# A change to a kernel

A Trainium2 kernel in raw Bass. Each change is traced through the code before it is run; then its result is given, and at the end why.

## The inputs

The reference program's inputs, by name, type and shape:

~~~text
x: float32 [2, 1024, 256]
ctx_1024: float32 [2, 77, 256]
L0_xattn_W_attn: float32 [256, 768]
L0_xattn_b_attn: float32 [768]
L0_xattn_W_proj: float32 [256, 256]
L0_xattn_b_proj: float32 [256]
L0_ffn_W_fc: float32 [1024, 256]
L0_ffn_ln_w: float32 [1024]
L0_ffn_ln_b: float32 [1024]
L0_ffn_W_proj: float32 [256, 1024]
~~~

## The kernel

This version passes the check below. Parts that the changes do not touch are left out, as marked.

~~~python
from contextlib import ExitStack
import concourse.bass as bass
from concourse import mybir
F32 = mybir.dt.float32
BF16 = mybir.dt.bfloat16
F16 = mybir.dt.float16
ALU = mybir.AluOpType
ACT = mybir.ActivationFunctionType
AX = mybir.AxisListType
B, T, D = 2, 1024, 256
MEM = 77
NH, HD = 16, 16
H = 1024
P = 128
KD = D // P
HG = 4
GB = NH // HG
NG = B * GB
S = MEM + T
KB = -(-S // P)
LAST = S - (KB - 1) * P
SP = 1104
CH = 512
NC = B * T // CH
CB = T // CH
TT = CH // P
HJ = H // P
LN_EPS = 1e-5
TERN_EPS = 1e-6
BIG = -1e30
LOWEST = -3.0e38
PAIRS = [(0, 0), (0, 1), (0, 2), (1, 0), (1, 1), (2, 0)]
KR = len(PAIRS) * HD
KM = KR + 3
BLOCKS = [[0, 3, 1, 2, 4], [0, 7, 1, 6, 2, 5, 3, 4, 8]]
STEPS = []
for _c in range(CB):
# ... lines 38 to 41 left out
NS = len(STEPS)
CEND = [max(s for s, st in enumerate(STEPS) if st[0] == c) for c in range(CB)]
DIAG = []
for _c, _j, _col, _tok, _w in STEPS:
    _a, _b = max(_tok, _j * P - MEM), min(_tok + _w, _j * P - MEM + P)
    DIAG.append((_a - _tok, _b - _a) if _b > _a else None)
NDIAG = sum(d is not None for d in DIAG)
UNITS = []
for _c in range(CB):
    _u = []
    for _i in range(_c * TT, (_c + 1) * TT):
        _n = MEM + P * (_i + 1)
        _u += [(_i, _s, _s * CH, min(CH, _n - _s * CH)) for _s in range(-(-_n // CH))]
    _u.sort(key=lambda u: u[3])
    _steps = sorted((n for n, st in enumerate(STEPS) if st[0] == _c), key=lambda n: (-STEPS[n][4], n))
    _steps.remove(CEND[_c])
    _mine = dict(zip(_steps, _u[1:])) | {CEND[_c]: _u[0]}
    UNITS += [_mine[n] for n in sorted(_mine)]
NU = len(UNITS)
assert NU == NS
UA = sum(u[0] < TT for u in UNITS)
MSLOTS = max(u[1] for u in UNITS) + 1
LOADS = len(PAIRS)
PRIME, DMA_PRIME = 1, 16
PB = 4
LAG = 2
def build(nc, x, ctx_in, w_attn, b_attn, w_proj, b_proj, w_fc, ln_w, ln_b, w_out, out):
    q_scr = nc.dram_tensor("q_scr", [NG, HG, HD, 3, T], BF16).ap()
    k_scr = nc.dram_tensor("k_scr", [NG, HG, HD, 3, SP], BF16).ap()
    v_scr = nc.dram_tensor("v_scr", [NG, KB * P, 2 * HG * HD], F32).ap()
    y_scr = nc.dram_tensor("y_scr", [B, GB, P, T], F32).ap()
    m_scr = nc.dram_tensor("m_scr", [3, HG * TT, P], BF16).ap()
# ... lines 74 to 78 left out
    with ExitStack() as es:
        def sb(name, shape, dt=F32):
            return es.enter_context(nc.sbuf_tensor(name, shape, dt))
        def sem(name):
            return es.enter_context(nc.semaphore(name))
        def sems(name, n):
            return [sem(f"{name}{i}") for i in range(n)]
        ps = es.enter_context(nc.psum_tensor("ps", [P, 8, CH], F32))
        ident = sb("ident", [P, P])
        identh = sb("identh", [P, P], BF16)
# ... lines 89 to 104 left out
        stq_m = [sb(f"stq_m{i}", [P, HG, T], BF16) for i in range(2)]
        stk_m = [sb(f"stk_m{i}", [P, HG, SP], BF16) for i in range(2)]
        stq_e = [sb(f"stq_e{i}", [P, HG, T], BF16) for i in range(2)]
        stk_e = [sb(f"stk_e{i}", [P, HG, SP], BF16) for i in range(2)]
        vst = [sb(f"vst{i}", [P, KB, HG, 2 * HD]) for i in range(2)]
        probs = [sb(f"probs{i}", [P, HG, CH]) for i in range(PB)]
        window = sb("window", [P, S], BF16)
        junk = [sb(f"junk{i}", [P, CH], BF16) for i in range(2)]
        mpart = [sb(f"mpart{i}", [P, HG, TT, MSLOTS]) for i in range(CB)]
        negm = sb("negm", [P, HG * TT])
        mres = sb("mres", [P, HG * TT])
        mparts = sb("mparts", [P, 3, HG * TT], BF16)
        mrows = sb("mrows", [3 * HG * TT, P], BF16)
# ... lines 118 to 145 left out
        def room(t, first, shape, dt=F32):
            v = t[:, :, :].rearrange("p a b -> p (a b)").bitcast(F32)
            a, b = shape
            words = a * b // (1 if dt == F32 else 2)
            v = v[:, first:first + words]
            return (v if dt == F32 else v.bitcast(dt)).rearrange("p (a b) -> p a b", b=b)
# ... lines 152 to 173 left out
        dve_w, dve_a, dve_b, pool_own = sem("dve_w"), sem("dve_a"), sem("dve_b"), sem("pool_own")
# ... lines 175 to 186 left out
        m_ld = sems("m_ld", 2)
        e_ld = sems("e_ld", 2)
        vs_ld = sems("vs_ld", 2)
        mx_full, mx_read = sems("mx_full", 2), sems("mx_read", 2)
        mp_ready, mt_full, mr_ready = sem("mp_ready"), sem("mt_full"), sem("mr_ready")
        mr_st, mr_ld = sem("mr_st"), sem("mr_ld")
        sc_full, pr_ready, sel_ready = sems("sc_full", 2), sems("pr_ready", 2), sems("sel_ready", 2)
        pv_done = sem("pv_done")
# ... lines 195 to 198 left out
        pj_full, x2_ready, dve_x, x2c_ready = sem("pj_full"), sem("x2_ready"), sem("dve_x"), sem("x2c_ready")
# ... lines 200 to 204 left out
        XT = ps[:, 0:2, :]
        QK = [ps[:, 2, :], ps[:, 3, :], ps[:, 6, :], ps[:, 7, :]]
        VV = [ps[:, 4, 0:D], ps[:, 5, 0:D]]
        CT = ps[:, 6, 0:B * KD * MEM]
        WT = [ps[:, 6, :].bitcast(F16), ps[:, 7, :].bitcast(F16)]
        CC = [ps[:, 0, 0:D], ps[:, 1, 0:D]]
        SC = [ps[:, 0:2, :], ps[:, 2:4, :]]
        MX = [ps[:, 4, :], ps[:, 5, :]]
        ACC = ps[:, 6, :]
        MT = ps[0:3 * HG * TT, 7, 0:P // 2].bitcast(BF16)
        YT = [ps[:, 0:2, :], ps[:, 2:4, :]]
        AT, LN = ps[:, 0:2, :], ps[:, 2:4, :]
        FC = [ps[:, 4, :], ps[:, 5, :]]
        FO = ps[:, 6:8, :]
        block = es.enter_context(nc.Block())
        def not_first(n):
            return not isinstance(n, int) or n > 0
        def prime(eng, value, *signals):
            for signal in signals:
                eng.sem_inc(signal, value)
        def wait_apart(eng, signal, count):
            if not isinstance(count, int):
                count = eng.to_reg(count)
            eng.wait_ge(const_ready, 6)
            eng.wait_ge(signal, count)
        def wait_all(eng, *waits):
            waits = [(sig, count if isinstance(count, int) else eng.to_reg(count)) for sig, count in waits]
            for signal, count in waits:
                eng.wait_ge(signal, count)
        def occ(i, off):
            return i + off // 2
        @block.sync
        def _(sp):
            prime(sp, PRIME, *sc_full)
            def load_x(n):
                if not_first(n):
                    sp.wait_ge(xn_ready, TT * n)
                sp.dma_start(x_a[:, :, :], x_ch[n]).then_inc(x_ld, 16)
# ... lines 243 to 246 left out
            sp.dma_start(bqk[:, :], b_attn[0:2 * D].rearrange("(m p) -> p m", p=P),
                         allow_slow_non_contiguous=True).then_inc(qkvw_ld, 16)
            sp.dma_start(bv[:, :], b_attn[2 * D:3 * D].partition_broadcast(P)).then_inc(qkvw_ld, 16)
            sp.dma_start(raw_fc, w_fc.rearrange("(p j) d -> p j d", j=HJ)).then_inc(fc_ld, 16)
# ... lines 251 to 265 left out
            v_tiles = v_st_view[:, MEM:S].rearrange("b (c i p) g d -> b c i p g d", i=TT, p=P)
            def store_chunk(n, more):
                for m in range(2 * KD):
                    sp.wait_ge(p3_ready, 2 * KD * n + m + 1)
                    dst = (q_tiles if m < KD else k_tiles)[n // CB, n % CB, m % KD]
                    sp.dma_start(dst, parts[m][:, :, :]).then_inc(qk_st[m], 16)
                    if m == 1 and more:
                        load_x(n + 2)
                for tt in range(TT):
                    sp.wait_ge(v_ready, TT * n + tt + 1)
                    sp.dma_start(v_tiles[n // CB, n % CB, tt],
                                 vtile[:, tt, :, :].rearrange("p (g h) d -> p g (h d)", g=GB)).then_inc(v_st[tt], 16)
            def stored(chunks):
                for done in qk_st + v_st:
                    sp.wait_ge(done, 16 * chunks)
            def load_stack(q_dst, k_dst, g, done):
                for r, (qa, ka) in enumerate(PAIRS):
                    rows = slice(r * HD, (r + 1) * HD)
                    sp.dma_start(q_dst[rows, :, :], q_scr[g, :, :, qa, :].rearrange("h d t -> d h t")).then_inc(done, 16)
                    sp.dma_start(k_dst[rows, :, 0:S], k_scr[g, :, :, ka, 0:S].rearrange("h d t -> d h t"))\
                        .then_inc(done, 16)
            def load_values(v_dst, g, done):
                sp.dma_start(v_dst[:, 0:KB - 1, :, :].rearrange("p j h d -> p j (h d)"),
                             v_scr[g, 0:(KB - 1) * P, :].rearrange("(j p) d -> p j d", p=P)).then_inc(done, 16)
                sp.dma_start(v_dst[0:LAST, KB - 1, :, :].rearrange("p h d -> p (h d)"),
                             v_scr[g, (KB - 1) * P:S, :]).then_inc(done, 16)
            def copy_stack(par, loads, *before):
                wait_all(sp, *before, (m_ld[par], 16 * 2 * LOADS * loads))
                sp.dma_start(stq_e[par][0:KR, :, :], stq_m[par][0:KR, :, :]).then_inc(e_ld[par], 16)
                sp.dma_start(stk_e[par][0:KR, :, 0:S], stk_m[par][0:KR, :, 0:S]).then_inc(e_ld[par], 16)
            def place_max_rows(par, c, q):
                sp.wait_ge(mr_ready, q + 1)
                sp.dma_start(m_scr.rearrange("a r t -> (a r) t"), mrows[:, :]).then_inc(mr_st, 16)
                sp.wait_ge(mr_st, 16 * q + 16)
                sp.dma_start(stq_e[par][KR:KM, :, c * CH:(c + 1) * CH],
                             m_scr.rearrange("a (h i) t -> a h (i t)", h=HG)).then_inc(mr_ld, 16)
            with sp.Fori(0, NC - 2) as n:
                store_chunk(n, True)
# ... lines 304 to 311 left out
            load_values(vst[0], 0, vs_ld[0])
            copy_stack(0, 1)
            stored(NC)
            place_max_rows(0, 0, 0)
            def slot(i, u, more_m, more_e):
                g = 2 * i + u
                place_max_rows(u, 1, 2 * g + 1)
                if more_e:
                    copy_stack(1 - u, occ(i, u + 1) + 1, (sc_full[1], PRIME + NS * g))
                if more_m:
                    wait_all(sp, (mx_full[1], 2 * NU * (g + 1)), (e_ld[u], 16 * 2 * (i + 1)))
                    load_stack(stq_m[u], stk_m[u], g + 2, m_ld[u])
                if more_e:
                    sp.wait_ge(pv_done, PB + NS * g)
                    load_values(vst[1 - u], g + 1, vs_ld[1 - u])
                sp.wait_ge(y_ready[0], PRIME + g + 1)
                sp.dma_start(y_scr[g // GB, g % GB, :, 0:CH], ystage[0][:, :]).then_inc(y_st[0], 16)
                if more_e:
                    place_max_rows(1 - u, 0, 2 * g + 2)
                sp.wait_ge(y_ready[1], PRIME + g + 1)
                sp.dma_start(y_scr[g // GB, g % GB, :, CH:T], ystage[1][:, :]).then_inc(y_st[1], 16)
            with sp.Fori(0, NG // 2 - 1) as i:
                slot(i, 0, True, True)
# ... lines 335 to 337 left out
            for c in range(CB):
                sp.wait_ge(y_st[c], DMA_PRIME + 16 * NG)
            y_ch = y_scr.rearrange("b g p (c t) -> b c p g t", c=CB)
            def load(n):
                if not_first(n):
                    sp.wait_ge(yt_full, 2 * n)
                sp.dma_start(yraw[:, :, :], y_ch[n // CB, n % CB]).then_inc(c_ld, 16)
                if not_first(n):
                    sp.wait_ge(xb_ready, n)
                sp.dma_start(x_a[:, :, :], x_ch[n]).then_inc(x3_ld, 16)
            def store(n):
                sp.wait_ge(o_ready, TT * n + TT)
                sp.dma_start(out_ch[n], o_t[:, :, :]).then_inc(o_st, 16)
# ... lines 351 to 359 left out
        def _(pool):
# ... lines 361 to 381 left out
            def token_deviations(n):
                pool.wait_ge(ve_ready, n + 1)
                pool.tensor_tensor(rs[:, :], ve[:, :], nhalf[:, :], ALU.pow).then_inc(rs_ready, 1)
            def third_parts(n):
                for m in range(2 * KD):
                    pool.wait_ge(p2_ready, 2 * KD * n + m + 1)
                    pool.tensor_tensor(parts[m][:, 2, :], resid[m][:, :], parts[m][:, 1, :],
                                       ALU.subtract).then_inc(p3_ready, 1)
# ... lines 390 to 400 left out
            def slot(i, u):
                g = 2 * i + u
                for s, (c, j, col, tok, w) in enumerate(STEPS):
                    if DIAG[s] is None:
                        continue
                    a, dw = DIAG[s]
                    rows = P if j < KB - 1 else LAST
                    for k in range(2):
                        wait_apart(pool, pr_ready[k], PRIME + NS * g + s + 1)
                        part = probs[(NS * u + s) % PB][0:rows, 2 * k:2 * k + 2, a:a + dw]
                        pool.affine_select(out=part, in_=part, compare_op=ALU.is_ge, fill=0.0,
                                           base=tok + a + MEM - P * j, pattern=[[0, 2], [1, dw]],
                                           channel_multiplier=-1).then_inc(sel_ready[k], 1)
# ... lines 414 to 418 left out
            def with_bias(n):
                pool.wait_ge(x3_ld, 16 * n + 16)
                if not_first(n):
                    pool.wait_ge(x2_ready, 2 * n)
                pool.tensor_tensor(xb[:, :, :], x_a[:, :, :],
                                   bpr[:, :].rearrange("p (o d) -> p o d", o=1).to_broadcast([P, TT, D]),
                                   ALU.add).then_inc(xb_ready, 1)
            def deviations(n):
                pool.wait_ge(ve3, n + 1)
                pool.tensor_tensor(rs[:, :], ve[:, :], nhalf[:, :], ALU.pow).then_inc(rs3, 1)
            def hidden_deviations(n, pair):
                pool.wait_ge(ve4, 2 * n + pair + 1)
                pool.tensor_tensor(rs_h[pair][:, :], ve_h[pair][:, :], nhalf[:, 0:2], ALU.pow).then_inc(rs4, 1)
            def squares(n):
                for j in range(HG):
                    pool.wait_ge(gel_ready, HJ * n + j + 1)
                    pool.tensor_tensor(sq[0][:, j, :], gel[j], gel[j], ALU.mult).then_inc(sq_ready[0], 1)
            def with_c2(n):
                if not_first(n):
                    pool.wait_ge(o_ready, TT * n)
                pool.tensor_tensor(x2c[:, :, :], x2[:, :, :],
                                   c2[:, :].rearrange("p (o d) -> p o d", o=1).to_broadcast([P, TT, D]),
                                   ALU.add).then_inc(x2c_ready, 1)
# ... lines 442 to 455 left out
        def _(act):
# ... lines 457 to 460 left out
            def turned_chunk(n):
                act.wait_ge(xT_full, n + 1)
                if not_first(n):
                    act.wait_ge(v_full, TT * n)
                for k in range(KD):
                    act.activation(xnT[:, k, :], XT[:, k, :], ACT.Copy).then_inc(xT_evac, 1)
            def first_parts(n):
                for m in range(2 * KD):
                    act.wait_ge(qk_full, 2 * KD * n + m + 1)
                    if not_first(n):
                        act.wait_ge(qk_st[m], 16 * n)
                    act.activation(parts[m][:, 0, :], QK[m], ACT.Identity, bias=bqk[:, m:m + 1]).then_inc(p1_ready, 1)
# ... lines 473 to 489 left out
            def slot(i, u):
                g = 2 * i + u
                def save(c):
                    act.wait_ge(pv_done, PB + NS * g + CEND[c] + 1)
                    act.wait_ge(y_st[c], DMA_PRIME + 16 * g)
                    act.activation(ystage[c][:, :], ACC, ACT.Copy).then_inc(y_ready[c], 1)
                for s, (c, j, col, tok, w) in enumerate(STEPS):
                    rows = P if j < KB - 1 else LAST
                    for k in range(2):
                        act.wait_ge(sc_full[k], PRIME + NS * g + s + 1)
                        act.wait_ge(pv_done, NS * g + s + 1)
                        act.activation(probs[(NS * u + s) % PB][0:rows, 2 * k:2 * k + 2, 0:w], SC[k][0:rows, :, 0:w],
                                       ACT.Exp, scale=HD ** -0.5).then_inc(pr_ready[k], 1)
                    if s == CEND[0] + LAG:
                        save(0)
                save(1)
# ... lines 506 to 508 left out
            with act.Fori(0, NC) as n:
# ... lines 510 to 518 left out
                for j in range(HG, HJ):
                    act.wait_ge(gel_ready, HJ * n + j + 1)
                    act.activation(sq[1][:, j % HG, :], gel[j], ACT.Square).then_inc(sq_ready[1], 1)
        @block.vector
        def _(dve):
            prime(dve, DMA_PRIME, o_st)
            own = [0]
            def chain(ins, signal=dve_w):
                own[0] += 1
                ins.then_inc(signal, 1)
                dve.wait_ge(signal, own[0])
            for par in range(2):
                dve.memset(stk_e[par][KR:KM, :, :], 1.0).then_inc(ones_ready, 1)
            dve.wait_ge(ctx_ld, 16 * B)
            dve.tensor_copy(vctx[:, :, :, 0:HD], ctx_t[:, :, :].rearrange("p b (h d) -> p b h d", d=HD))\
# ... lines 534 to 538 left out
            def token_statistics(n):
                dve.wait_ge(x_ld, 16 * n + 16)
                for tt in range(TT):
                    dve.bn_stats(stats[:, tt, :], x_a[:, tt, :]).then_inc(dve_a, 1)
                wait_apart(dve, dve_a, 2 * TT * n + TT)
                for tt in range(TT):
                    dve.bn_aggr(mv[:, tt, :], stats[:, tt, :]).then_inc(dve_a, 1)
                dve.wait_ge(dve_a, 2 * TT * n + 2 * TT)
                dve.tensor_scalar(ve[:, :], mv[:, :, 1], LN_EPS, None, ALU.add).then_inc(ve_ready, 1)
            def normalise_tokens(n):
                dve.wait_ge(rs_ready, n + 1)
                if not_first(n):
                    dve.wait_ge(xT_full, n)
                for tt in range(TT):
                    dve.tensor_scalar(xn[:, tt, :], x_a[:, tt, :], mv[:, tt, 0:1], rs[:, tt:tt + 1],
                                      ALU.subtract, ALU.mult).then_inc(xn_ready, 1)
            def second_parts(n, tiles):
                for m in tiles:
                    dve.wait_ge(p1_ready, 2 * KD * n + m + 1)
                    if not_first(n):
                        dve.wait_ge(p3_ready, 2 * KD * (n - 1) + m + 1)
                    dve.scalar_tensor_tensor(resid[m][:, :], QK[m], bqk[:, m:m + 1], parts[m][:, 0, :],
                                             ALU.add, ALU.subtract).then_inc(r_ready, 1)
                    dve.wait_ge(r_ready, 2 * KD * n + m + 1)
                    dve.tensor_copy(parts[m][:, 1, :], resid[m][:, :]).then_inc(p2_ready, 1)
            def value_tiles(n):
                for tt in range(TT):
                    dve.wait_ge(v_full, TT * n + tt + 1)
                    if not_first(n):
                        dve.wait_ge(v_st[tt], 16 * n)
                    dve.tensor_tensor(vtile[:, tt, :, 0:HD], VV[tt % 2].rearrange("p (h d) -> p h d", d=HD),
                                      bv[:, :].rearrange("p (h d) -> p h d", d=HD), ALU.add).then_inc(v_ready, 1)
            def absolute_sums():
                dve.wait_ge(fc_ld, 16)
                dve.tensor_reduce(gam[:, 0:1], raw_fc, AX.XY, ALU.add, apply_absolute_value=True).then_inc(abs_ready, 1)
                dve.wait_ge(wo_ld, 16)
                dve.tensor_reduce(gam[:, 1:2], raw_out, AX.XY, ALU.add, apply_absolute_value=True)\
                    .then_inc(abs_ready, 1)
            def ternarise():
                dve.wait_ge(gam_full, 1)
                chain(dve.tensor_scalar(gam[:, 2:4], VV[0][:, 0:2], TERN_EPS, 0.5, ALU.add, ALU.mult))
                chain(dve.tensor_scalar(gam[:, 4:6], gam[:, 2:4], -1.0, None, ALU.mult))
                for which, (raw, dst) in enumerate(((raw_fc, tern_fcv), (raw_out, tern_outv))):
                    r2 = raw.rearrange("p a b -> p (a b)")
                    chain(dve.tensor_scalar(tern_a, r2, gam[:, 4 + which:5 + which], None, ALU.is_lt))
                    dve.scalar_tensor_tensor(dst.rearrange("p a b -> p (a b)"), r2, gam[:, 2 + which:3 + which],
                                             tern_a, ALU.is_gt, ALU.subtract).then_inc(tern_ready, 1)
                    dve.wait_ge(tern_ready, which + 1)
            token_statistics(0)
            normalise_tokens(0)
# ... lines 589 to 605 left out
            def unit(G, nu):
                qi, slot_, key, w = UNITS[nu]
                c, ti = qi // TT, qi % TT
                start = S - (MEM + P * (qi + 1)) + key
                for h in range(HG):
                    use = 2 * NU * G + 2 * nu + h // 2
                    wait_apart(dve, mx_full[h % 2], use + 1)
                    dve.tensor_tensor_reduce(junk[h % 2][:, 0:w], MX[h % 2][:, 0:w], window[:, start:start + w], 1.0, LOWEST,
                                             ALU.add, ALU.max, mpart[c][:, h, ti, slot_:slot_ + 1])\
                        .then_inc(mx_read[h % 2], 1)
            def split_max(G, c):
                q = CB * G + c
                done = 2 * NU * G + 2 * (UA if c == 0 else NU)
                dve.wait_ge(mx_read[0], done)
                dve.wait_ge(mx_read[1], done)
                dve.tensor_reduce(negm[:, :], mpart[c][:, :, :, :], AX.X, ALU.max, negate=True).then_inc(dve_b, 1)
                dve.wait_ge(dve_b, 4 * q + 1)
                dve.wait_ge(mt_full, q)
                dve.tensor_copy(mparts[:, 0, :], negm[:, :]).then_inc(dve_b, 1)
                dve.wait_ge(dve_b, 4 * q + 2)
                dve.tensor_tensor(mres[:, :], negm[:, :], mparts[:, 0, :], ALU.subtract).then_inc(dve_b, 1)
                dve.wait_ge(dve_b, 4 * q + 3)
                dve.tensor_copy(mparts[:, 1, :], mres[:, :]).then_inc(dve_b, 1)
                dve.wait_ge(dve_b, 4 * q + 4)
                dve.tensor_tensor(mparts[:, 2, :], mres[:, :], mparts[:, 1, :], ALU.subtract).then_inc(mp_ready, 1)
            def rows_out(q):
                dve.wait_ge(mt_full, q + 1)
                dve.wait_ge(mr_st, 16 * q)
                dve.tensor_copy(mrows[:, :], MT).then_inc(mr_ready, 1)
            def max_pass(G, first_rows):
                for nu in range(NU):
                    unit(G, nu)
                    if nu == 0 and first_rows is not None:
                        rows_out(first_rows)
                    if nu == UA - 1:
                        split_max(G, 0)
                    if nu == UA + 1:
                        rows_out(CB * G)
                split_max(G, 1)
            dve.wait_ge(const_ready, 6)
            dve.wait_ge(ones_ready, 6)
            max_pass(0, None)
            with dve.Fori(0, NG // 2 - 1) as i:
                for u in range(2):
                    max_pass(2 * i + u + 1, CB * (2 * i + u) + 1)
            max_pass(NG - 1, CB * (NG - 2) + 1)
            rows_out(CB * (NG - 1) + 1)
            def normalise(n):
                for pair in range(2):
                    tiles = slice(2 * pair, 2 * pair + 2)
                    dve.wait_ge(yt_full, 2 * n + pair + 1)
                    y4 = YT[pair].rearrange("p t (h r) -> p (t h) r", r=2 * HD)
                    dve.reciprocal(rden[pair][:, :], y4[:, :, HD]).then_inc(dve_y, 1)
                    dve.wait_ge(dve_y, 2 * n + pair + 1)
                    dve.tensor_tensor(yn[:, tiles, :].rearrange("p t (h d) -> p (t h) d", d=HD), y4[:, :, 0:HD],
                                      rden[pair][:, :].rearrange("p (h o) -> p h o", o=1).to_broadcast([P, 2 * NH, HD]),
                                      ALU.mult).then_inc(yn_ready, 1)
            def second_norm(n):
# ... lines 664 to 666 left out
                for pair in range(2):
                    tiles = slice(2 * pair, 2 * pair + 2)
                    dve.wait_ge(pj_full, 2 * n + pair + 1)
                    dve.tensor_tensor(x2[:, tiles, :], FC[pair].rearrange("p (t d) -> p t d", d=D), xb[:, tiles, :],
                                      ALU.add).then_inc(x2_ready, 1)
                    dve.wait_ge(x2_ready, 2 * n + pair + 1)
                    for tt in range(2 * pair, 2 * pair + 2):
                        dve.bn_stats(stats[:, tt, :], x2[:, tt, :]).then_inc(dve_x, 1)
                wait_apart(dve, dve_x, 2 * TT * n + TT)
                for tt in range(TT):
                    dve.bn_aggr(mv[:, tt, :], stats[:, tt, :]).then_inc(dve_x, 1)
                dve.wait_ge(dve_x, 2 * TT * n + 2 * TT)
                dve.tensor_scalar(ve[:, :], mv[:, :, 1], LN_EPS, None, ALU.add).then_inc(ve3, 1)
                dve.wait_ge(rs3, n + 1)
                for tt in range(TT):
                    dve.tensor_scalar(xn[:, tt, :], x2[:, tt, :], mv[:, tt, 0:1], rs[:, tt:tt + 1],
                                      ALU.subtract, ALU.mult).then_inc(xn3, 1)
            def low_parts(n):
                for k in range(KD):
                    dve.wait_ge(hi_ready, KD * n + k + 1)
                    dve.tensor_tensor(lo[:, k, :], LN[:, k, :], hi[:, k, :], ALU.subtract).then_inc(lo_ready, 1)
            def sum_squares(n, half):
                dve.wait_ge(sq_ready[half], HG * n + HG)
                dve.tensor_reduce((ssq, ssq2)[half][:, :], sq[half][:, :, :].rearrange("p j t -> p t j"), AX.X,
                                  ALU.add).then_inc(ssq_ready, 1)
            def finish(n, pair):
                if pair == 0:
# ... lines 694 to 700 left out
                dve.scalar_tensor_tensor(t1[:, 0, :], c1[:, :], moments[pair][:, 0, 0:1], FO[:, 0, 0:D],
                                         ALU.mult, ALU.add).then_inc(dve_e, 1)
                dve.wait_ge(dve_e, own_base + 2)
                dve.scalar_tensor_tensor(ve_h[pair][:, :], moments[pair][:, :, 1], LN_EPS, msq[pair][:, :],
# ... lines 705 to 731 left out
        def _(pe):
# ... lines 733 to 741 left out
            def turn_chunk(n):
                for tt in range(TT):
                    pe.wait_ge(xn_ready, TT * n + tt + 1)
                    for k in range(KD):
                        ins = pe.transpose(XT[:, k, tt * P:(tt + 1) * P], xn[:, tt, k * P:(k + 1) * P], ident[:, :])
                ins.then_inc(xT_full, 1)
            def queries_keys(n):
                pe.wait_ge(xT_evac, KD * n + KD)
                for m in range(2 * KD):
                    if not_first(n):
                        pe.wait_ge(r_ready, 2 * KD * (n - 1) + m + 1)
                    for k in range(KD):
                        ins = pe.matmul(QK[m], wqkv[:, k, m * P:(m + 1) * P], xnT[:, k, :],
                                        start=(k == 0), stop=(k == KD - 1))
                    ins.then_inc(qk_full, 1)
            def values(n, tiles):
                for tt in tiles:
                    if not_first(n) or tt >= 2:
                        pe.wait_ge(v_ready, TT * n + tt - 1)
                    for k in range(KD):
                        ins = pe.matmul(VV[tt % 2], xnT[:, k, tt * P:(tt + 1) * P], wqkv[:, k, 2 * D:3 * D],
                                        start=(k == 0), stop=(k == KD - 1))
                    ins.then_inc(v_full, 1)
            def turn_weights():
                for r in range(2 * KD):
                    k = r % KD
                    pe.wait_ge(tern_ready, 1 + (r >= KD))
                    if r < 2:
                        pe.wait_ge(r_ready, 2 * KD)
                    else:
                        pe.wait_ge(wt_read, r - 1)
                    for j in range(HJ):
                        src = tern_fcv[:, j, k * P:(k + 1) * P] if r < KD else tern_outv[:, k, j:H:HJ]
                        ins = pe.transpose(WT[r % 2][:, j * P:(j + 1) * P], src, identt[:, :])
                    ins.then_inc(wt_full, 1)
            def fold_norm():
                pe.wait_ge(w2_ready, 2)
                for which in range(2):
                    for j in range(HJ):
                        lhs, rhs = (ones[:, :], w2[:, j, 0:D]) if which == 0 else (lnb_wide[:, j, :], wT[:, j, :])
                        ins = pe.matmul(CC[which], lhs, rhs, start=(j == 0), stop=(j == HJ - 1))
                    ins.then_inc(cc_full, 1)
# ... lines 784 to 786 left out
            pe.wait_ge(abs_ready, 2)
            pe.matmul(VV[0][:, 0:2], mean_w[:, :], gam[:, 0:2], start=True, stop=True).then_inc(gam_full, 1)
            turn_weights()
            values(0, range(TT))
# ... lines 791 to 794 left out
                turn_chunk(n + 1)
            queries_keys(NC - 1)
            values(NC - 1, range(TT))
            def max_heads(G, par, nu, heads):
                qi, slot_, key, w = UNITS[nu]
                for h in heads:
                    use = 2 * NU * G + 2 * nu + h // 2
                    pe.wait_ge(mx_read[h % 2], use)
                    ins = pe.matmul(MX[h % 2][:, 0:w], stq_m[par][0:KR, h, qi * P:(qi + 1) * P],
                                    stk_m[par][0:KR, h, key:key + w], start=True, stop=True)
                    ins.then_inc(mx_full[h % 2], 1)
            def turn_rows(q):
                pe.wait_ge(mr_ready, q)
                wait_apart(pe, mp_ready, q + 1)
                pe.transpose(MT, mparts[:, :, :].rearrange("p a r -> p (a r)"), identh[:, :]).then_inc(mt_full, 1)
            def slot(i, u, more):
                g = 2 * i + u
                pe.wait_ge(e_ld[u], 16 * 2 * (i + 1))
                pe.wait_ge(vs_ld[u], 16 * 2 * (i + 1))
                if more:
                    pe.wait_ge(m_ld[1 - u], 16 * 2 * LOADS * (occ(i, u + 1) + 1))
                def pv(s):
                    c, j, col, tok, w = STEPS[s]
                    rows = P if j < KB - 1 else LAST
                    if j == 0:
                        pe.wait_ge(y_ready[1 - c], PRIME + g + c)
                    for h in range(HG):
                        if h % 2 == 0:
                            if DIAG[s] is None:
                                pe.wait_ge(pr_ready[h // 2], PRIME + NS * g + s + 1)
                            else:
                                done = sum(d is not None for d in DIAG[:s + 1])
                                pe.wait_ge(sel_ready[h // 2], NDIAG * g + done)
                        ins = pe.matmul(ACC[32 * h:32 * h + 32, col:col + w], vst[u][0:rows, j, h, :],
                                        probs[(NS * u + s) % PB][0:rows, h, 0:w], start=(j == 0),
                                        stop=(s == CEND[c]), skip_group_check=True)
                    ins.then_inc(pv_done, 1)
                for s, (c, j, col, tok, w) in enumerate(STEPS):
                    rows = P if j < KB - 1 else LAST
                    if j == 0:
                        pe.wait_ge(mr_ld, 16 * (CB * g + c + 1))
                    for k in range(2):
                        pe.wait_ge(pr_ready[k], PRIME + NS * g + s)
                        for h in (2 * k, 2 * k + 1):
                            ins = pe.matmul(SC[k][0:rows, h % 2, 0:w], stk_e[u][0:KM, h, j * P:j * P + rows],
                                            stq_e[u][0:KM, h, tok:tok + w], start=True, stop=True)
                        ins.then_inc(sc_full[k], 1)
                        if k == 1 and s >= LAG:
                            pv(s - LAG)
                        if more:
                            max_heads(g + 1, 1 - u, s, (2 * k, 2 * k + 1))
                    if s == 0:
                        turn_rows(CB * g + 1)
                    if s == UA + 1 and more:
                        turn_rows(CB * g + 2)
                for s in range(NS - LAG, NS):
                    pv(s)
            pe.wait_ge(m_ld[0], 16 * 2 * LOADS)
            pe.wait_ge(v_ready, TT * NC)
            for nu in range(NU):
                max_heads(0, 0, nu, range(HG))
                if nu == UA + 1:
                    turn_rows(0)
                if nu == UA + 2:
                    fold_norm()
            pe.wait_ge(cc_read, 2)
# ... lines 861 to 866 left out
            pe.wait_ge(late_ld, 32)
            pe.wait_ge(y_ready[1], PRIME + NG)
            def turn_attention(n):
                pe.wait_ge(c_ld, 16 * n + 16)
                if not_first(n):
                    pe.wait_ge(lo_ready, KD * n)
                for tt in range(TT):
                    for gg in range(GB):
                        ins = pe.transpose(YT[tt // 2][:, tt % 2, gg * P:(gg + 1) * P],
                                           yraw[:, gg, tt * P:(tt + 1) * P], ident[:, :])
                    if tt % 2 == 1:
                        ins.then_inc(yt_full, 1)
            def turn_features(n):
                for tt in range(TT):
                    if tt % 2 == 0:
                        pe.wait_ge(yn_ready, 2 * n + tt // 2 + 1)
                    for k in range(KD):
                        ins = pe.transpose(AT[:, k, tt * P:(tt + 1) * P], yn[:, tt, k * P:(k + 1) * P], ident[:, :])
                ins.then_inc(at_full, 1)
            def project(n):
                pe.wait_ge(ynT_ready, KD * n + KD)
                if not_first(n):
                    pe.wait_ge(gel_ready, HJ * n)
                for tt in range(TT):
                    for k in range(KD):
                        ins = pe.matmul(FC[tt // 2][:, (tt % 2) * D:(tt % 2 + 1) * D], ynT[:, k, tt * P:(tt + 1) * P],
                                        wpr[:, k, :], start=(k == 0), stop=(k == KD - 1), skip_group_check=True)
                    if tt % 2 == 1:
                        ins.then_inc(pj_full, 1)
            def turn_norm(n):
                for tt in range(TT):
                    pe.wait_ge(xn3, TT * n + tt + 1)
                    for k in range(KD):
                        ins = pe.transpose(LN[:, k, tt * P:(tt + 1) * P], xn[:, tt, k * P:(k + 1) * P], ident[:, :])
                ins.then_inc(ln_full, 1)
            def hidden(n):
                pe.wait_ge(hi_ready, KD * n + KD)
                pe.wait_ge(lo_ready, KD * n + KD)
                for j in range(HJ):
                    if j >= 2:
                        pe.wait_ge(gel_ready, HJ * n + j - 1)
                    for k in range(KD):
                        for part in (hi, lo):
                            ins = pe.matmul(FC[j % 2], fcT[:, k, j, :], part[:, k, :],
                                            start=(k == 0 and part is hi), stop=(k == KD - 1 and part is lo))
                    ins.then_inc(fc_full, 1)
            def second(n, tt):
                if tt == 0:
                    pe.wait_ge(gel_ready, HJ * n + HJ)
                if tt % 2 == 0:
                    pe.wait_ge(fo_read, PRIME + 2 * n + tt // 2)
                for j in range(HJ):
                    pe.matmul(FO[:, tt % 2, 0:D + 1], gel[j][:, tt * P:(tt + 1) * P], w2[:, j, 0:D + 1],
                              start=(j == 0), stop=(j == HJ - 1), skip_group_check=True)
            def mean_squares(n, pair):
                if pair == 0:
                    pe.wait_ge(ssq_ready, 2 * n + 2)
                for t in range(2):
                    tt = 2 * pair + t
                    for half, part in enumerate((ssq, ssq2)):
                        ins = pe.matmul(FO[:, t, D + 1:D + 2], part[:, tt * P:(tt + 1) * P], w2[:, 0, D:D + 1],
                                        start=False, stop=(half == 1), skip_group_check=True)
                ins.then_inc(fo_full, 1)
# ... lines 930 to 950 left out
_INS = ["x", "ctx_1024", "L0_xattn_W_attn", "L0_xattn_b_attn", "L0_xattn_W_proj", "L0_xattn_b_proj",
        "L0_ffn_W_fc", "L0_ffn_ln_w", "L0_ffn_ln_b", "L0_ffn_W_proj"]
def kernel(**inputs):
# ... lines 954 to 959 left out
    for name in _INS:
        a = _np.ascontiguousarray(inputs[name])
        arrays[f"in_{name}"] = a
        args.append(nc.dram_tensor(f"in_{name}", a.shape, _mybir.dt.from_np(a.dtype), kind="ExternalInput").ap())
    args.append(nc.dram_tensor("out_0", (B, T, D), F32, kind="ExternalOutput").ap())
# ... lines 965 to 968 left out
~~~

## The check

Each version is built for the chip and then run in the instruction-level simulator with its race detector on. The run must end, and the outputs must be finite and agree with the reference within bounds. A version can fail by a data race, a semaphore race, a deadlock, NaN or inf, wrong values, a read of memory that it has not written, or a refusal by the build. The simulator fills memory that was never written with NaN and refuses most reads of bytes that still belong to an earlier tile.

## Change 1, to the kernel above

~~~diff
--- before.py
+++ after.py
@@ -52,16 +52,22 @@
     for _i in range(_c * TT, (_c + 1) * TT):
         _n = MEM + P * (_i + 1)
         _u += [(_i, _s, _s * CH, min(CH, _n - _s * CH)) for _s in range(-(-_n // CH))]
-    _u.sort(key=lambda u: u[3])
+    _u.sort(key=lambda u: -u[3])
     _steps = sorted((n for n, st in enumerate(STEPS) if st[0] == _c), key=lambda n: (-STEPS[n][4], n))
-    _steps.remove(CEND[_c])
-    _mine = dict(zip(_steps, _u[1:])) | {CEND[_c]: _u[0]}
+    _mine = dict(zip(_steps, _u))
     UNITS += [_mine[n] for n in sorted(_mine)]
 NU = len(UNITS)
 assert NU == NS
 UA = sum(u[0] < TT for u in UNITS)
 MSLOTS = max(u[1] for u in UNITS) + 1
 LOADS = len(PAIRS)
+MXB = 3
+ROWS_AT = (0, UA + 1)
+ITEMS = HG * NU + 2
+def item(nu, h):
+    return HG * nu + h + sum(nu > at for at in ROWS_AT)
+def rows_item(which):
+    return HG * (ROWS_AT[which] + 1) + which
 PRIME, DMA_PRIME = 1, 16
 PB = 4
 LAG = 2
@@ -109,7 +115,7 @@
         vst = [sb(f"vst{i}", [P, KB, HG, 2 * HD]) for i in range(2)]
         probs = [sb(f"probs{i}", [P, HG, CH]) for i in range(PB)]
         window = sb("window", [P, S], BF16)
-        junk = [sb(f"junk{i}", [P, CH], BF16) for i in range(2)]
+        junk = [sb(f"junk{i}", [P, CH], BF16) for i in range(MXB)]
         mpart = [sb(f"mpart{i}", [P, HG, TT, MSLOTS]) for i in range(CB)]
         negm = sb("negm", [P, HG * TT])
         mres = sb("mres", [P, HG * TT])
@@ -187,8 +193,7 @@
         m_ld = sems("m_ld", 2)
         e_ld = sems("e_ld", 2)
         vs_ld = sems("vs_ld", 2)
-        mx_full, mx_read = sems("mx_full", 2), sems("mx_read", 2)
-        mp_ready, mt_full, mr_ready = sem("mp_ready"), sem("mt_full"), sem("mr_ready")
+        mx_full, mx_read, mp_ready = sem("mx_full"), sem("mx_read"), sem("mp_ready")
         mr_st, mr_ld = sem("mr_st"), sem("mr_ld")
         sc_full, pr_ready, sel_ready = sems("sc_full", 2), sems("pr_ready", 2), sems("sel_ready", 2)
         pv_done = sem("pv_done")
@@ -209,9 +214,9 @@
         WT = [ps[:, 6, :].bitcast(F16), ps[:, 7, :].bitcast(F16)]
         CC = [ps[:, 0, 0:D], ps[:, 1, 0:D]]
         SC = [ps[:, 0:2, :], ps[:, 2:4, :]]
-        MX = [ps[:, 4, :], ps[:, 5, :]]
+        MX = [ps[:, b, :] for b in (4, 5, 7)]
         ACC = ps[:, 6, :]
-        MT = ps[0:3 * HG * TT, 7, 0:P // 2].bitcast(BF16)
+        MT = [mx[0:3 * HG * TT, 0:P // 2].bitcast(BF16) for mx in MX]
         YT = [ps[:, 0:2, :], ps[:, 2:4, :]]
         AT, LN = ps[:, 0:2, :], ps[:, 2:4, :]
         FC = [ps[:, 4, :], ps[:, 5, :]]
@@ -222,11 +227,22 @@
         def prime(eng, value, *signals):
             for signal in signals:
                 eng.sem_inc(signal, value)
-        def wait_apart(eng, signal, count):
-            if not isinstance(count, int):
-                count = eng.to_reg(count)
+        def wait_apart(eng, *waits):
+            waits = [(signal, count if isinstance(count, int) else eng.to_reg(count)) for signal, count in waits]
             eng.wait_ge(const_ready, 6)
-            eng.wait_ge(signal, count)
+            for signal, count in waits:
+                eng.wait_ge(signal, count)
+        def items_before(g, local):
+            if isinstance(g, int) and g == -1 and local <= rows_item(0):
+                return local
+            return ITEMS * (g + 1) + local - 1
+        def bank_free(g, local):
+            earlier = local - MXB
+            if earlier >= 0:
+                return items_before(g, earlier) + 1
+            if isinstance(g, int) and g == -1:
+                return 0
+            return items_before(g - 1, max(k for k in range(ITEMS) if k % MXB == local % MXB)) + 1
         def wait_all(eng, *waits):
             waits = [(sig, count if isinstance(count, int) else eng.to_reg(count)) for sig, count in waits]
             for signal, count in waits:
@@ -293,8 +309,8 @@
                 wait_all(sp, *before, (m_ld[par], 16 * 2 * LOADS * loads))
                 sp.dma_start(stq_e[par][0:KR, :, :], stq_m[par][0:KR, :, :]).then_inc(e_ld[par], 16)
                 sp.dma_start(stk_e[par][0:KR, :, 0:S], stk_m[par][0:KR, :, 0:S]).then_inc(e_ld[par], 16)
-            def place_max_rows(par, c, q):
-                sp.wait_ge(mr_ready, q + 1)
+            def place_max_rows(par, c, q, g):
+                sp.wait_ge(mx_read, items_before(g, rows_item(1 - c)) + 1)
                 sp.dma_start(m_scr.rearrange("a r t -> (a r) t"), mrows[:, :]).then_inc(mr_st, 16)
                 sp.wait_ge(mr_st, 16 * q + 16)
                 sp.dma_start(stq_e[par][KR:KM, :, c * CH:(c + 1) * CH],
@@ -312,14 +328,14 @@
             load_values(vst[0], 0, vs_ld[0])
             copy_stack(0, 1)
             stored(NC)
-            place_max_rows(0, 0, 0)
+            place_max_rows(0, 0, 0, -1)
             def slot(i, u, more_m, more_e):
                 g = 2 * i + u
-                place_max_rows(u, 1, 2 * g + 1)
+                place_max_rows(u, 1, 2 * g + 1, g)
                 if more_e:
                     copy_stack(1 - u, occ(i, u + 1) + 1, (sc_full[1], PRIME + NS * g))
                 if more_m:
-                    wait_all(sp, (mx_full[1], 2 * NU * (g + 1)), (e_ld[u], 16 * 2 * (i + 1)))
+                    wait_all(sp, (mx_full, items_before(g, 0)), (e_ld[u], 16 * 2 * (i + 1)))
                     load_stack(stq_m[u], stk_m[u], g + 2, m_ld[u])
                 if more_e:
                     sp.wait_ge(pv_done, PB + NS * g)
@@ -327,7 +343,7 @@
                 sp.wait_ge(y_ready[0], PRIME + g + 1)
                 sp.dma_start(y_scr[g // GB, g % GB, :, 0:CH], ystage[0][:, :]).then_inc(y_st[0], 16)
                 if more_e:
-                    place_max_rows(1 - u, 0, 2 * g + 2)
+                    place_max_rows(1 - u, 0, 2 * g + 2, g)
                 sp.wait_ge(y_ready[1], PRIME + g + 1)
                 sp.dma_start(y_scr[g // GB, g % GB, :, CH:T], ystage[1][:, :]).then_inc(y_st[1], 16)
             with sp.Fori(0, NG // 2 - 1) as i:
@@ -406,7 +422,7 @@
                     a, dw = DIAG[s]
                     rows = P if j < KB - 1 else LAST
                     for k in range(2):
-                        wait_apart(pool, pr_ready[k], PRIME + NS * g + s + 1)
+                        wait_apart(pool, (pr_ready[k], PRIME + NS * g + s + 1))
                         part = probs[(NS * u + s) % PB][0:rows, 2 * k:2 * k + 2, a:a + dw]
                         pool.affine_select(out=part, in_=part, compare_op=ALU.is_ge, fill=0.0,
                                            base=tok + a + MEM - P * j, pattern=[[0, 2], [1, dw]],
@@ -540,7 +556,7 @@
                 dve.wait_ge(x_ld, 16 * n + 16)
                 for tt in range(TT):
                     dve.bn_stats(stats[:, tt, :], x_a[:, tt, :]).then_inc(dve_a, 1)
-                wait_apart(dve, dve_a, 2 * TT * n + TT)
+                wait_apart(dve, (dve_a, 2 * TT * n + TT))
                 for tt in range(TT):
                     dve.bn_aggr(mv[:, tt, :], stats[:, tt, :]).then_inc(dve_a, 1)
                 dve.wait_ge(dve_a, 2 * TT * n + 2 * TT)
@@ -608,19 +624,16 @@
                 c, ti = qi // TT, qi % TT
                 start = S - (MEM + P * (qi + 1)) + key
                 for h in range(HG):
-                    use = 2 * NU * G + 2 * nu + h // 2
-                    wait_apart(dve, mx_full[h % 2], use + 1)
-                    dve.tensor_tensor_reduce(junk[h % 2][:, 0:w], MX[h % 2][:, 0:w], window[:, start:start + w], 1.0, LOWEST,
-                                             ALU.add, ALU.max, mpart[c][:, h, ti, slot_:slot_ + 1])\
-                        .then_inc(mx_read[h % 2], 1)
+                    local = item(nu, h)
+                    wait_apart(dve, (mx_full, items_before(G - 1, local) + 1))
+                    dve.tensor_tensor_reduce(junk[local % MXB][:, 0:w], MX[local % MXB][:, 0:w], window[:, start:start + w],
+                                             1.0, LOWEST, ALU.add, ALU.max, mpart[c][:, h, ti, slot_:slot_ + 1])\
+                        .then_inc(mx_read, 1)
             def split_max(G, c):
                 q = CB * G + c
-                done = 2 * NU * G + 2 * (UA if c == 0 else NU)
-                dve.wait_ge(mx_read[0], done)
-                dve.wait_ge(mx_read[1], done)
+                dve.wait_ge(mx_read, items_before(G - 1, item((UA if c == 0 else NU) - 1, HG - 1)) + 1)
                 dve.tensor_reduce(negm[:, :], mpart[c][:, :, :, :], AX.X, ALU.max, negate=True).then_inc(dve_b, 1)
                 dve.wait_ge(dve_b, 4 * q + 1)
-                dve.wait_ge(mt_full, q)
                 dve.tensor_copy(mparts[:, 0, :], negm[:, :]).then_inc(dve_b, 1)
                 dve.wait_ge(dve_b, 4 * q + 2)
                 dve.tensor_tensor(mres[:, :], negm[:, :], mparts[:, 0, :], ALU.subtract).then_inc(dve_b, 1)
@@ -628,19 +641,20 @@
                 dve.tensor_copy(mparts[:, 1, :], mres[:, :]).then_inc(dve_b, 1)
                 dve.wait_ge(dve_b, 4 * q + 4)
                 dve.tensor_tensor(mparts[:, 2, :], mres[:, :], mparts[:, 1, :], ALU.subtract).then_inc(mp_ready, 1)
-            def rows_out(q):
-                dve.wait_ge(mt_full, q + 1)
-                dve.wait_ge(mr_st, 16 * q)
-                dve.tensor_copy(mrows[:, :], MT).then_inc(mr_ready, 1)
+            def rows_out(q, which, g):
+                dve.wait_ge(mx_full, items_before(g, rows_item(which)) + 1)
+                if not_first(q):
+                    dve.wait_ge(mr_st, 16 * q)
+                dve.tensor_copy(mrows[:, :], MT[rows_item(which) % MXB]).then_inc(mx_read, 1)
             def max_pass(G, first_rows):
                 for nu in range(NU):
                     unit(G, nu)
-                    if nu == 0 and first_rows is not None:
-                        rows_out(first_rows)
+                    if nu == ROWS_AT[0] and first_rows is not None:
+                        rows_out(first_rows, 0, G - 1)
                     if nu == UA - 1:
                         split_max(G, 0)
-                    if nu == UA + 1:
-                        rows_out(CB * G)
+                    if nu == ROWS_AT[1]:
+                        rows_out(CB * G, 1, G - 1)
                 split_max(G, 1)
             dve.wait_ge(const_ready, 6)
             dve.wait_ge(ones_ready, 6)
@@ -649,7 +663,7 @@
                 for u in range(2):
                     max_pass(2 * i + u + 1, CB * (2 * i + u) + 1)
             max_pass(NG - 1, CB * (NG - 2) + 1)
-            rows_out(CB * (NG - 1) + 1)
+            rows_out(CB * (NG - 1) + 1, 0, NG - 1)
             def normalise(n):
                 for pair in range(2):
                     tiles = slice(2 * pair, 2 * pair + 2)
@@ -672,7 +686,7 @@
                     dve.wait_ge(x2_ready, 2 * n + pair + 1)
                     for tt in range(2 * pair, 2 * pair + 2):
                         dve.bn_stats(stats[:, tt, :], x2[:, tt, :]).then_inc(dve_x, 1)
-                wait_apart(dve, dve_x, 2 * TT * n + TT)
+                wait_apart(dve, (dve_x, 2 * TT * n + TT))
                 for tt in range(TT):
                     dve.bn_aggr(mv[:, tt, :], stats[:, tt, :]).then_inc(dve_x, 1)
                 dve.wait_ge(dve_x, 2 * TT * n + 2 * TT)
@@ -795,18 +809,21 @@
                 turn_chunk(n + 1)
             queries_keys(NC - 1)
             values(NC - 1, range(TT))
-            def max_heads(G, par, nu, heads):
+            def bank_wait(g, local):
+                free = bank_free(g, local)
+                if not_first(free):
+                    pe.wait_ge(mx_read, free)
+            def max_head(G, par, nu, h):
                 qi, slot_, key, w = UNITS[nu]
-                for h in heads:
-                    use = 2 * NU * G + 2 * nu + h // 2
-                    pe.wait_ge(mx_read[h % 2], use)
-                    ins = pe.matmul(MX[h % 2][:, 0:w], stq_m[par][0:KR, h, qi * P:(qi + 1) * P],
-                                    stk_m[par][0:KR, h, key:key + w], start=True, stop=True)
-                    ins.then_inc(mx_full[h % 2], 1)
-            def turn_rows(q):
-                pe.wait_ge(mr_ready, q)
-                wait_apart(pe, mp_ready, q + 1)
-                pe.transpose(MT, mparts[:, :, :].rearrange("p a r -> p (a r)"), identh[:, :]).then_inc(mt_full, 1)
+                local = item(nu, h)
+                bank_wait(G - 1, local)
+                pe.matmul(MX[local % MXB][:, 0:w], stq_m[par][0:KR, h, qi * P:(qi + 1) * P],
+                          stk_m[par][0:KR, h, key:key + w], start=True, stop=True).then_inc(mx_full, 1)
+            def turn_rows(q, which, g):
+                local = rows_item(which)
+                wait_apart(pe, (mx_read, bank_free(g, local)), (mp_ready, q + 1))
+                pe.transpose(MT[local % MXB], mparts[:, :, :].rearrange("p a r -> p (a r)"), identh[:, :])\
+                    .then_inc(mx_full, 1)
             def slot(i, u, more):
                 g = 2 * i + u
                 pe.wait_ge(e_ld[u], 16 * 2 * (i + 1))
@@ -833,28 +850,33 @@
                     rows = P if j < KB - 1 else LAST
                     if j == 0:
                         pe.wait_ge(mr_ld, 16 * (CB * g + c + 1))
+                    if more:
+                        max_head(g + 1, 1 - u, s, 0)
                     for k in range(2):
                         pe.wait_ge(pr_ready[k], PRIME + NS * g + s)
                         for h in (2 * k, 2 * k + 1):
                             ins = pe.matmul(SC[k][0:rows, h % 2, 0:w], stk_e[u][0:KM, h, j * P:j * P + rows],
                                             stq_e[u][0:KM, h, tok:tok + w], start=True, stop=True)
+                            if h == 2 and more:
+                                max_head(g + 1, 1 - u, s, 2)
                         ins.then_inc(sc_full[k], 1)
-                        if k == 1 and s >= LAG:
-                            pv(s - LAG)
                         if more:
-                            max_heads(g + 1, 1 - u, s, (2 * k, 2 * k + 1))
-                    if s == 0:
-                        turn_rows(CB * g + 1)
-                    if s == UA + 1 and more:
-                        turn_rows(CB * g + 2)
+                            max_head(g + 1, 1 - u, s, 2 * k + 1)
+                    if s >= LAG:
+                        pv(s - LAG)
+                    if s == ROWS_AT[0]:
+                        turn_rows(CB * g + 1, 0, g)
+                    if s == ROWS_AT[1] and more:
+                        turn_rows(CB * g + 2, 1, g)
                 for s in range(NS - LAG, NS):
                     pv(s)
             pe.wait_ge(m_ld[0], 16 * 2 * LOADS)
             pe.wait_ge(v_ready, TT * NC)
             for nu in range(NU):
-                max_heads(0, 0, nu, range(HG))
-                if nu == UA + 1:
-                    turn_rows(0)
+                for h in range(HG):
+                    max_head(0, 0, nu, h)
+                if nu == ROWS_AT[1]:
+                    turn_rows(0, 1, -1)
                 if nu == UA + 2:
                     fold_norm()
             pe.wait_ge(cc_read, 2)
~~~

### Trace

1. Hunks in diff order.
- `UNITS` order: each chunk is sorted by falling width and zipped with all its steps; `CEND` loses its special unit.
- `MXB`, `ROWS_AT`, `ITEMS`, `item`, `rows_item`: one numbering of max heads and row transposes.
- `junk`: three buffers instead of two.
- `mx_full` and `mx_read` become single semaphores; `mt_full` and `mr_ready` go.
- `MX` takes banks 4, 5, 7; `MT` becomes a view of each of them.
- `wait_apart` takes pairs; `items_before` and `bank_free` compute counts.
- SP: `place_max_rows` waits `mx_read`, `load_stack` waits `mx_full`.
- Pool and statistics: call form only.
- DVE: `unit`, `split_max`, `rows_out`, `max_pass` use the new counts.
- PE: `max_head`, `bank_wait`, `turn_rows`; a new interleaving in `slot`, and new calls in the prologue.

2. Constants. S = 77 + 1024 = 1101, KB = 9, LAST = 77. `BLOCKS` has 5 and 9 entries, so NS = 14. Units of chunk 0 have n = 205, 333, 461, 589, giving 1+1+1+2 = 5; chunk 1 has n = 717, 845, 973, 1101, giving 2+2+2+3 = 9. NU = 14 and UA = 5. `ROWS_AT` = (0, 6) and ITEMS = 58. `rows_item(0)` = 4 and `rows_item(1)` = 4*7+1 = 29. `item(0,3)` = 3, `item(1,0)` = 5, `item(6,3)` = 28, `item(7,0)` = 30, `item(13,3)` = 57. The numbering has no gap or clash. NG = 8.

3. Does the new unit order break a chunk boundary? Units of chunk 0 still land on steps of chunk 0, and nu = 0..4 stay chunk 0. `split_max(G, 0)` at nu = 4 covers them. Each unit carries its own `slot_`, `key` and `w`, so order does not change the maxima.

4. Prologue, g = -1. PE issues locals 0, 1, 2, 3, 5, 6, ... with no local 4. `items_before(-1, 3)` = 3; `items_before(-1, 5)` = 58*0+5-1 = 4. Local 7 (bank 1) has earlier = 4, which was never issued: `bank_free` = 4+1 = 5. The fifth item is local 5, issued before 7, and the true previous user of bank 1, local 1, is among those five. Safe and reachable. Row item 29 comes after 28 items; the total is 56+1 = 57, and `items_before(0, 0)` = 58-1 = 57 agrees.

5. Steady slot, g = 0. PE order within a step is head 0 before the k loop, head 1 after k = 0, head 2 at `h == 2`, head 3 after k = 1, then `turn_rows` where due. That is 0, 1, 2, 3, 4 on step 0, as DVE consumes them: unit 0's four heads, then `rows_out(first_rows, 0, G - 1)`. Local 0 follows local 57, both in bank 0: `bank_free(0,0)` = `items_before(-1,57)`+1 = 57, all prior items read. Local 4 waits for `items_before(0,1)`+1 = 58, the read of local 1 in bank 1. Local 29 (bank 2) waits for local 26. DVE reaches both without needing the waiting item, so no cycle arises here. The slot adds 58 items, to 115 = `items_before(1,0)`.

6. Removed waits. `split_max` lost `dve.wait_ge(mt_full, q)`, which kept `mparts` from being overwritten under transpose q-1. For q = 2G, `rows_out(2G-1)` ran at nu = 0 of the same pass and waited on `mx_full` for that transpose; for q = 2G+1, `rows_out(2G)` at nu = 6 did. Closed by `dve.wait_ge(mx_full, items_before(g, rows_item(which)) + 1)`. PE's `mr_ready` wait guarded `MT` reuse; `bank_free` now does. `mrows` still waits `mr_st`.

7. SP counts. `place_max_rows(0, 0, 0, -1)` waits for `items_before(-1,29)`+1 = 29, which is right. `load_stack` waits for `mx_full` ≥ 58(g+1)-1, all heads of pass g issued and completed, so no head still reads `stq_m[u]`.

8. Bank 7 now receives max heads from the prologue's local 2, earlier than the old `MT`. Previous users are `QK[3]` and `WT[1]`. PE waits `v_ready` ≥ TT*NC first; whether DVE's last `second_parts` and the `WT` readers precede that value depends on lines left out (473 to 489, 589 to 605, 791 to 794). No finding rests on it.

9. Operands. `MT` views are 48 partitions by 64 fp32 words, seen as 128 bf16 from a bank start: a unit-step, even, 4-byte-aligned transpose output, where the Trainium skill's PSUM page says 2-byte pairs land at their own addresses. DVE reads one PSUM input with `window` in SBUF. One more `junk` adds 1 KiB per partition.

10. Last slot, g = 7. Does the formula still match the items issued? The printed DVE calls fix the totals: `max_pass(0, None)` gives 57 `mx_read`; the Fori has 3 trips of two passes, G = 1..6, each 58; `max_pass(NG - 1, ...)` is G = 7, another 58. The sum is 57 + 7*58 = 463 = `items_before(7,0)`. Then comes `rows_out(CB * (NG - 1) + 1, 0, NG - 1)`, which waits for `mx_full` ≥ `items_before(7,4)`+1 = 58*8+4-1+1 = 468.

11. Who supplies 468? The heads of pass 8 do not exist. With `more` false, PE issues no `max_head` in this slot; its only item is the transpose, raising `mx_full` to at most 464. That transpose itself waits `mx_read` ≥ `bank_free(7,4)` = `items_before(7,1)`+1 = 464+1-1+1 = 465, against 463 available. `items_before` has an exception for `g == -1` alone, where local 4 is missing; none covers g = 7, where locals 0 to 3 are missing.

12. Could the left-out call of the last slot rescue it with `more` true? Local 3 would wait for `items_before(7,0)`+1 = 464 reads, and DVE's 464th read is the `rows_out` that waits for 468. It still stops. Symbolic or integer g yields the same numbers. SP's `place_max_rows(u, 1, 15, 7)` waits `mx_read` ≥ 468, so `mr_ld` never reaches the value that chunk 1 needs. No other line increments `mx_read` or `mx_full`.

13. Weighing. Through group 6's slot the counts agree and the riskiest new access, bank 7's early use, is undecided by printed lines. At step 0 of the last slot PE waits for 465 of 463, DVE for 468 of at most 464, and SP behind them. This holds on every schedule. The forecast is a hang: the run should never end.

Verdict before the run: it deadlocks (chance of passing: 3 in 100).

### Result

The version deadlocked.

~~~text
DeadlockException: Deadlock detected!
simulate(): machine quiescent with 6 timeline(s) still parked — deadlock:
  Core 0: PE waits for DVE, DVE waits for PE.
  The program has branches, so an instruction said to be still to come may never run.
  Core 0: PE is stuck at I-4451 (EventSemaphore, just before kernel.py:825): mx_read (Sem154) is 463 and must be >= 465. DVE I-2629 (TensorCopy, kernel.py:648) would add 1, but comes 1 instruction after I-2628, where DVE is stuck.
  Core 0: DVE is stuck at I-2628 (EventSemaphore, just before kernel.py:648): mx_full (Sem153) is 463 and must be >= 468. PE I-4452 (Matmult, kernel.py:825) would add 1, but comes 1 instruction after I-4451, where PE is stuck.
  Core 0: ACT is stuck at I-1157 (EventSemaphore, just before kernel.py:517): sc_full0 (Sem158) is 100 and must be >= 101. PE I-4455 (Matmult, kernel.py:858) would add 1, but comes 3 instructions after I-4451, where PE is stuck; 12 more instructions would add to it.
  Core 0: PL is stuck at I-774 (TensorScalarAffineSelect, kernel.py:427): pr_ready0 (Sem160) is 100 and must be >= 101. ACT I-1020 (Activation, kernel.py:517) adds 1 on each pass of its loop, and ACT is stuck in that loop at I-1157; 27 more instructions would add to it.
  Core 0: SP is stuck at I-539 (DMACopy, kernel.py:314): mx_read (Sem154) is 463 and must be >= 468. DVE I-2629 (TensorCopy, kernel.py:648) would add 1, but comes 1 instruction after I-2628, where DVE is stuck.
~~~

## Trying a fix

Steps 10 to 12 found this: `items_before(7, 4)` counts four heads of a pass 8 that never exists. PE parks at `mx_read` 465 of 463, DVE and SP at 468. The repair must make both helpers exclude those heads, giving 461 for PE and 464 for DVE and SP.

~~~diff
--- before.py
+++ after.py
@@ -236,8 +236,10 @@
             if isinstance(g, int) and g == -1 and local <= rows_item(0):
                 return local
+            if isinstance(g, int) and g == NG - 1:
+                return ITEMS * NG - 1
             return ITEMS * (g + 1) + local - 1
         def bank_free(g, local):
             earlier = local - MXB
-            if earlier >= 0:
+            if earlier >= 0 and not (isinstance(g, int) and g == NG - 1):
                 return items_before(g, earlier) + 1
             if isinstance(g, int) and g == -1:
~~~

PE's last transpose waits for 461 reads, through local 55, the previous user of bank 5, and DVE has made 463. It raises `mx_full` to 464, which `rows_out` awaits; that copy raises `mx_read` to SP's 464. The exceptions need an integer `g` in the left-out last slot call, which is likely. No space is added. A fault in the third phase's bank reuse, not reached before, could show, but the printed waits order it, so a pass is likely. Chance of passing: 87 in 100.

The patched version passed the check.

The pass bears out the counts of 461 and 464, though it prints neither; the patched version was not run on a chip. The patch cures the fault and gives up no overlap and no part of the change. Its constant in `items_before` ignores `local`, which suffices because the transpose is the last slot's only item. That the left-out call of this slot passes an integer `g` was a guess marked as likely, and the pass fits it.

## Why change 1 failed

A `wait_ge` is satisfiable only if the increments that are issued add up to its count, so a closed count has to leave out items that the last group lacks, unless something else supplies their increments. The rule comes from the code and the message.

Before the change, `mt_full` and `mr_ready` counted transposes and their copies alone, so missing heads could not shift those counts.

A chip would hang as well; the Trainium skill's "Debugging Trainium Hangs" lists unsatisfiable semaphore waits as a cause (not run).

The trace in hindsight. The forecast was right. Step 11, on step 10's totals, decided it.

Step 5 is false in one number: "`items_before(0,1)`+1 = 58". The value is 58·1 + 1 − 1 = 58 before the addition, so the wait is for 59. Its conclusion stands, since DVE's 59th read is local 1.

Step 8 left bank 7's early use open because it rested on left-out lines; the patched version keeps that use and passes, which settles it for the simulator only. Steps 11 and 12 covered the left-out call of the last slot by working `more` false and then true; PE's stop in `turn_rows` right after step 0 fits `more` false.

To carry over. When per-bank semaphores are merged into one count with a closed formula, total the increments for the first and the last group separately, and compare each wait there with the items that are really issued.
